# A change to a kernel

A Trainium2 kernel in raw Bass. Each change is traced through the code before it is run; then its result is given, and at the end why.

## The inputs

The reference program's inputs, by name, type and shape:

~~~text
x: float32 [2500, 512]
src: int32 [40000]
dst: int32 [40000]
edge_type_10: int32 [40000]
edge_weight: float32 [40000]
L0_gnn_Wq: float32 [2, 512, 512]
L0_gnn_bq: float32 [2, 512]
L0_gnn_Wk: float32 [2, 512, 512]
L0_gnn_bk: float32 [2, 512]
L0_gnn_Wv: float32 [2, 512, 512]
L0_gnn_bv: float32 [2, 512]
L0_gnn_Ws: float32 [2, 512, 512]
L0_gnn_bs: float32 [2, 512]
L0_gnn_W1: float32 [512, 1024]
L0_gnn_b1: float32 [1024]
L0_gnn_W2: float32 [1024, 512]
L0_gnn_b2: float32 [512]
L0_gnn_ln_g: float32 [512]
L0_gnn_ln_b: float32 [512]
~~~

## The kernel

This version passes the check below. Parts that the changes do not touch are left out, as marked.

~~~python
import concourse.bass as bass
from concourse import mybir
from contextlib import ExitStack
F32 = mybir.dt.float32
F32R = mybir.dt.float32r
U8 = mybir.dt.uint8
BF16 = mybir.dt.bfloat16
I32 = mybir.dt.int32
ALU = mybir.AluOpType
ACT = mybir.ActivationFunctionType
AX = mybir.AxisListType
P = 128
NODES, EDGES, C, HEADS, LAYERS = 2500, 40000, 512, 8, 2
HID = 2 * C
D = C // HEADS
# ... lines 16 to 18 left out
ROWS = BLOCKS * P
TPS = 2
# ... lines 21 to 23 left out
FINE = FINE_ROWS + BLOCKS - 1
FINE_GROUPS = -(-FINE // P)
FINE_TABLE = FINE_GROUPS * P
SCORE_STEPS = -(-FINE // TPS)
STEPS = SCORE_STEPS
TILES = STEPS * TPS
# ... lines 30 to 33 left out
HALF = 8
TAIL = SCORE_STEPS % HALF
BODY = 2 * HALF
USES = BODY + 1
HALVES = -(-STEPS // HALF)
LISTED = HALVES * HALF
MIXED = -(-STEPS // BODY)
LONE = BLOCKS + BLOCKS % 2
RING, V_RING = HALF, BODY
# ... lines 43 to 46 left out
HOT_STEPS, HOTS = 2, 4
# ... lines 48 to 57 left out
BIG = 1e30
PAD_DST = 1 << 20
EPS = 1e-5
assert TILES == FINE and LISTED * TPS <= SCORED and LONE // TPS <= STEPS // BODY
assert SCORED <= FINE_TABLE and SCORED == -(-SCORE_STEPS // HALF) * HALF * TPS
# ... lines 63 to 66 left out
class Phase:
    def __init__(self, nc, stack, tag):
        self.nc, self.stack, self.tag, self.sems = nc, stack, tag, []
    def sb(self, name, shape, dt=F32):
        return self.stack.enter_context(self.nc.sbuf_tensor(f"{self.tag}_{name}", shape, dt))
    def ps(self, name, shape):
        return self.stack.enter_context(self.nc.psum_tensor(f"{self.tag}_{name}", shape, F32))
    def sem(self, name):
        self.sems.append(self.nc.alloc_semaphore(f"{self.tag}_{name}"))
        return self.sems[-1]
# ... lines 77 to 79 left out
def chain(eng, sem):
    count = [0]
    def link(ins):
        count[0] += 1
        ins.then_inc(sem, 1)
        eng.wait_ge(sem, count[0])
# ... lines 86 to 92 left out
        ph = Phase(nc, stack, "const")
# ... lines 94 to 118 left out
def first_keys(nc, k):
    with ExitStack() as stack:
        ph = Phase(nc, stack, "keys0")
# ... lines 122 to 131 left out
        split_at = (w_k, k.wq, k.w_v, k.w_skip)
        bias_rows = (k.bq, k.bv, k.bs)
        half = lambda i: slice(i * KC // 2, (i + 1) * KC // 2)
# ... lines 135 to 137 left out
        count, start = ph.sb("count", [P, BLOCKS + 1]), ph.sb("start", [P, BLOCKS + 1])
        start_i, stop = ph.sb("start_i", [P, BLOCKS + 1], I32), ph.sb("stop", [P, BLOCKS])
        rows_i = ph.sb("rows_i", [P, BLOCKS], I32)
        first, size, begins, ends_at = (ph.sb(n, [P, BLOCKS]) for n in ("first", "size", "begins", "ends_at"))
        share, share_first, share_begins, share_ends = (ph.sb(n, [P, 2, BLOCKS]) for n in
                                                        ("share", "share_first", "share_begins", "share_ends"))
        passed, rank, place, order = (ph.sb(n, [P, BLOCKS]) for n in ("passed", "rank", "place", "order"))
        pairs, pairs_i = ph.sb("pairs", [P, 1]), ph.sb("pairs_i", [P, 1], I32)
        before, sizes_before = ph.sb("before", [P, BLOCKS, BLOCKS]), ph.sb("sizes_before", [P, 2, BLOCKS, BLOCKS])
# ... lines 147 to 209 left out
        MIXED_GROUP = P // TPS // BODY
# ... lines 211 to 214 left out
        with nc.Block(no_gpsimd_drain=True) as block:
            @block.sync
            def _(sp):
# ... lines 218 to 225 left out
                for b in range(BLOCKS):
# ... lines 227 to 241 left out
                    sp.dma_start(k.k_d[b * P:(b + 1) * P, :], k_out[:, b % KS, :]).then_inc(k_stored[b % KS], 16)
# ... lines 243 to 261 left out
            def _(pool):
                pool.wait_ge(w_hi, 1)
                nc.gpsimd.tensor_tensor(k.wq[1][:], raw[:, 1], k.wq[0][:].bitcast(F32), ALU.subtract).then_inc(w_lo, 1)
                nc.gpsimd.memset(k.edge[:], 0.0).then_inc(edge_cleared, 1)
                pool.wait_ge(rows_known, 1)
                for g in range(FINE_GROUPS):
                    at = bass.IndirectOffsetOnAxis(ap=row_i[1][:, g:g + 1], axis=0)
                    nc.gpsimd.indirect_dma_start(fine_src_i[:, g, :], None,
                                                 k.src.rearrange("r (t e) -> (r t) e", e=P), at).then_inc(fine_in, 16)
                    nc.gpsimd.indirect_dma_start(fine_dst_i[:, g, :], None,
                                                 k.dst.rearrange("(r e) -> r e", e=P), at).then_inc(fine_in, 16)
                pool.wait_ge(rows_known, 2)
                for g in range(FINE_GROUPS):
                    at = bass.IndirectOffsetOnAxis(ap=row_i[0][:, g:g + 1], axis=0)
                    nc.gpsimd.indirect_dma_start(src_i[:, g, :], None,
                                                 k.src.rearrange("r (t e) -> (r t) e", e=P), at).then_inc(edges_in, 16)
                    nc.gpsimd.indirect_dma_start(sdst_i[:, g, :], None,
# ... lines 279 to 287 left out
            def _(pe):
                def turn(b):
# ... lines 290 to 296 left out
                def turn_tables():
# ... lines 298 to 301 left out
                    for which, table in enumerate((fine_src, key)):
                        for g in range(FINE_GROUPS):
                            last = nc.tensor.transpose(fine_pair(which, g), table[:, g, :], k.ident[:])
                    last.then_inc(tables_turned, 1)
                def turn_steps():
# ... lines 307 to 309 left out
                    for i in range(2):
                        for g in range(FINE_GROUPS):
# ... lines 312 to 314 left out
                            nc.tensor.matmul(mixed_ps[:, i, g * m:(g + 1) * m], of_entry[0][:, g, i:i + 1],
                                             k.ident[:, 1:P:TPS * BODY], start=True, stop=True)
                    for which, table in enumerate((src_f, local)):
                        for g in range(FINE_GROUPS):
                            last = nc.tensor.transpose(pair(which, g), table[:, g, :], k.ident[:])
# ... lines 320 to 339 left out
                turn(0)
                turn(1)
# ... lines 342 to 346 left out
                for b in range(1, BLOCKS):
                    if b + 1 < BLOCKS:
                        turn(b + 1)
# ... lines 350 to 353 left out
                    if b == 1:
                        pe.wait_ge(counted, 1)
                        nc.tensor.matmul(small[:, 0:BLOCKS + 1], k.ones[:], count[:], start=True, stop=True).then_inc(summed, 1)
# ... lines 357 to 365 left out
            def _(act):
# ... lines 367 to 381 left out
                def take_sources():
                    act.wait_ge(tables_turned, 1)
                    for g in range(FINE_GROUPS):
                        at = listed(g, SCORED)
                        last = nc.scalar.copy(k.src_t[:, at], fine_pair(0, g)[:, 0:at.stop - at.start])
# ... lines 387 to 390 left out
                def take_step_sources():
                    act.wait_ge(steps_turned, 1)
                    for g in range(FINE_GROUPS):
                        at = listed(g, SCORED)
                        nc.scalar.copy(k.step_src[:, at], pair(0, g)[:, 0:at.stop - at.start])
# ... lines 396 to 426 left out
            def _(dve):
# ... lines 428 to 447 left out
                def count_below(first, stop):
                    for b in range(first, stop):
                        last = v.tensor_scalar(below[:, b, :], dst_f[:], float(b * P), 0.0, ALU.is_lt, ALU.add,
                                               accum_out=count[:, b:b + 1])
                    return last
                SHIFT = P.bit_length() - 1
                def sizes():
# ... lines 455 to 460 left out
                    link(v.tensor_copy(first[:], rows_i[:]))
# ... lines 462 to 464 left out
                    link(v.tensor_tensor(size[:], stop[:], first[:], ALU.subtract))
# ... lines 466 to 494 left out
                def tiles_of_places():
# ... lines 496 to 498 left out
                    v.tensor_tensor(of_block[1][:, 1, :], first[:], begins[:], ALU.subtract)
# ... lines 500 to 502 left out
                def lone_tiles():
# ... lines 504 to 507 left out
                    v.tensor_copy(share_first[:, 1], first[:])
                    link(v.tensor_tensor(share[:, 0], size[:], share[:, 1], ALU.subtract))
                    v.tensor_tensor(share_first[:, 0], first[:], share[:, 1], ALU.add)
# ... lines 511 to 522 left out
                def entries_of_steps():
                    m = TPS * BODY
# ... lines 525 to 538 left out
                def rows_of_steps():
# ... lines 540 to 544 left out
                    link(v.tensor_tensor(sizes_before[:, 0, 0, :], begins[:], first[:], ALU.subtract))
# ... lines 546 to 679 left out
                    if 1 <= b < BLOCKS - 1:
                        low_part(b + 1)
                    take_keys(b)
                    between(b)
        ph.give_back()
def side_product(nc, out, xt, w, bias, ones, c, n):
    if c == KC:
        return nc.tensor.matmul(out, ones, bias, start=False, stop=True)
    a, b = ((0, 0), (0, 1), (1, 0))[n]
# ... lines 689 to 708 stand in the diff
        for turn in range(turns):
            gather_half(turns * it + turn, turn, it)
    for turn in range(halves % turns):
        gather_half(halves // turns * turns + turn, turn, halves // turns)
    if steps % HALF:
        gather_half(halves, halves % turns, halves // turns, steps % HALF)
def score(nc, k, layer):
    with ExitStack() as stack:
        ph = Phase(nc, stack, f"score{layer}")
# ... lines 718 to 721 left out
        rows = in_work(RING * TPS * C).rearrange("p (r t n) -> p r t n", t=TPS, n=C)
        prod = in_work(PRODS * TPS * C).rearrange("p (r t n) -> p r t n", t=TPS, n=C)
        index = in_work(2 * HALF * TPS).bitcast(I32).rearrange("p (q n) -> p q n", q=2)
# ... lines 725 to 739 left out
        gathered_before = [layer * -(-(SCORE_STEPS - r) // RING) for r in range(RING)]
        first_index, index_ready = ph.sem("first_index"), ph.sem("index_ready")
        asked = ph.sem("asked")
        local_in = [ph.sem(f"local_in{i}") for i in range(LOCALS)]
        squared, hot_ready, q_ready = ph.sem("squared"), ph.sem("hot_ready"), ph.sem("q_ready")
        multiplied, dve_summed = ph.sem("multiplied"), ph.sem("dve_summed")
# ... lines 746 to 748 left out
        v_product, v_done, v_stored = ph.sem("v_product"), ph.sem("v_done"), ph.sem("v_stored")
        skip_product, skip_done, skip_stored = ph.sem("skip_product"), ph.sem("skip_done"), ph.sem("skip_stored")
        if later:
            w_raw_in = [ph.sem("w_raw_in0"), ph.sem("w_raw_in1")]
            w_hi, w_lo = ph.sem("w_hi"), ph.sem("w_lo")
            matrices, split_at = (k.Wv, k.Ws), (k.w_v, k.w_skip)
        FULL = (BLOCKS - 1) // 2
        PAIRS = HALF // HOT_STEPS
        assert FULL * 2 + 1 == BLOCKS - 1 and SCORE_STEPS == BLOCKS * HALF + TAIL and TAIL % HOT_STEPS == 0 and 2 < TAIL < HALF
# ... lines 758 to 765 stand in the diff
                for s in range(EARLY):
                    for t in range(TPS):
                        at = bass.IndirectOffsetOnAxis(ap=k.step_src[:, s * TPS + t:s * TPS + t + 1], axis=0)
                        nc.gpsimd.indirect_dma_start(k.v_ring[:, s, t, :], None, k.v_d, at).then_inc(k.v_in[s], 16)
            @block.sync
            def _(sp):
                def load_local(pair, slot):
                    sp.dma_start(local[:, slot, :], k.local_d[bass.ds(sp.snap(pair * PAIR), PAIR)].partition_broadcast(P)
                                 ).then_inc(local_in[slot], 16)
# ... lines 775 to 789 left out
                def run_half(half, q, skip_before, place, next_place, now_base):
# ... lines 791 to 803 left out
                    if place is not None:
                        node = first_node(place)
                        sp.wait_ge(v_done, half + 2)
                        sp.dma_start(k.v_d[bass.ds(node, P), :], v_out[:]).then_inc(v_stored, 16)
# ... lines 808 to 827 left out
                sp.dma_start(k.v_d[bass.ds(node, P), :], v_out[:]).then_inc(v_stored, 16)
                run_half(1, 1, 1, 2, 3, True)
                with sp.Fori(1, FULL) as it:
# ... lines 831 to 843 left out
            def _(pe):
                pe.sem_inc(q_ready, RING)
                def product(item, u, half):
                    which, i = item // SIDE, item % SIDE
                    c, n = (KC, 0) if i == SIDE - 1 else (i // 3, i % 3)
                    out, w, done = ((new_q, k.wq, q_product), (new_v, k.w_v, v_product), (new_skip, k.w_skip, skip_product))[which]
# ... lines 850 to 862 left out
                def body(it, sides):
                    for h in range(len(sides)):
                        half = 2 * it + h
                        u = 1 - h
                        items = {"all": range(OUTS * SIDE), "rest": range(SIDE, OUTS * SIDE), None: ()}[sides[h]]
                        for s in range(HALF if len(sides) == 2 else TAIL):
                            n = BODY * it + HALF * h + s
                            if s * TPS % HALF == 0:
                                places = eight_values(nc, mybir.EngineType.PE, k.place_row, HALF * TPS * half + s * TPS, BLOCKS - 1)
                            if s % HOT_STEPS == 0:
                                pe.wait_ge(hot_ready, PAIRS * half + s // HOT_STEPS + 1)
                            if s == Q_BY and sides[h] == "all":
                                pe.wait_ge(q_split, half + 2)
                            pe.wait_ge(multiplied, n + RING - 1)
                            for t in range(TPS):
                                parts = q[:, bass.ds(places[s * TPS % HALF + t] * (2 * C), 2 * C)]
                                e = (s % HOT_STEPS * TPS + t) * P
                                for part in range(2):
                                    last = nc.tensor.matmul(q_ps[s % 2][:, t, :], hot[:, s // HOT_STEPS % 2, e:e + P],
                                                            parts[:, part * C:(part + 1) * C], start=part == 0, stop=part == 1)
                            last.then_inc(q_ready, 1)
                            for i in range(s * PER_STEP, (s + 1) * PER_STEP):
                                if i < len(items):
                                    if i == 0:
                                        pe.wait_ge(xt_in[u], 16 * (it + h + 1))
                                    product(items[i], u, half)
                pe.wait_ge(xt_in[0], 16)
                for i in range(SIDE):
                    c, n = (KC, 0) if i == SIDE - 1 else (i // 3, i % 3)
                    last = side_product(nc, new_q[:], xt[:, 0], k.wq, k.bias[0:2, :], k.ones[0:2, :].bitcast(F32R), c, n)
                last.then_inc(q_product, 1)
                pe.wait_ge(q_split, 1)
                with pe.Fori(0, FULL) as it:
                    body(it, ("all", "all"))
                body(FULL, ("all", "rest"))
                body(FULL + 1, (None,))
            @block.vector
            def _(dve):
                def multiply(step, s, times):
                    dve.wait_ge(k.k_in[s % RING], 16 * TPS * (gathered_before[s % RING] + times))
                    dve.wait_ge(q_ready, step)
                    dve.wait_ge(dve_summed, step)
                    nc.vector.tensor_tensor(prod[:, s % PRODS], q_ps[s % 2][:], rows[:, s % RING], ALU.mult
                                            ).then_inc(multiplied, 1)
                def add_up(n, step, s):
                    dve.wait_ge(multiplied, step)
                    nc.vector.tensor_reduce(
                        k.edge[:, bass.ds(n * TPS + 1, TPS), :],
                        prod[:, s % PRODS].rearrange("p t (h d) -> p t h d", d=D), AX.X, ALU.add
# ... lines 912 to 920 left out
                sources = k.src_t
                dve.sem_inc(index_ready, 1)
                dve.sem_inc(multiplied, RING)
                dve.sem_inc(dve_summed, PRODS + RING)
# ... lines 925 to 931 left out
                def body(it, sides, weights=False):
                    for h in range(len(sides)):
                        half = 2 * it + h
                        n = BODY * it + HALF * h
                        ends = len(sides) == 1
                        steps = TAIL if ends else HALF
                        step = None
                        for s in range(steps):
                            before, step = step, dve.snap(n + (s + RING + 1))
                            multiply(step, s, half + 1)
                            if s == 0 and not ends:
                                nc.vector.tensor_copy(index[:, 1 - h, :], sources[:, bass.ds((half + 1) * HALF * TPS, HALF * TPS)]
                                                      ).then_inc(index_ready, 1)
                            if weights and h == 0 and s in (0, 2):
                                weight_low(s // 2)
                            if s > 0:
                                add_up(n + s - 1, before, s - 1)
                            if s == 1 and sides[h][0]:
                                take_skip(half)
                            if s == 3 and sides[h][1]:
                                q_low(half + 1)
                        add_up(n + steps - 1, step, steps - 1)
                q_low(0)
                body(0, ((False, True), (True, True)), later)
                with dve.Fori(1, FULL) as it:
                    body(it, ((True, True), (True, True)))
                body(FULL, ((True, True), (True, False)))
                body(FULL + 1, ((True, False),))
            @block.scalar
            def _(act):
# ... lines 962 to 968 left out
                def one_hot(pair, part, slot, times):
                    act.wait_ge(local_in[part], 16 * times)
                    nc.scalar.activation(hot[:, slot, :], local[:, part, :], ACT.Square, bias=k.iota_col[:, 0:1], scale=-1.0
                                         ).then_inc(squared, 1)
                    act.wait_ge(squared, pair + 1)
                    nc.scalar.activation(hot[:, slot, :], hot[:, slot, :].bitcast(F32), ACT.Relu, bias=k.ones[:, 0:1], scale=-1.0
# ... lines 975 to 985 left out
                def body(it, sides, weights=False):
                    ends = len(sides) == 1
                    for s in range(TAIL if ends else BODY):
                        half = 2 * it + s // HALF
                        n = BODY * it + s
                        if s % HOT_STEPS == HOT_STEPS - 1 and not (ends and s >= TAIL - 2 * HOT_STEPS + 1):
                            ahead = s % HALF // HOT_STEPS + 2
                            act.wait_ge(multiplied, n + RING + 1)
                            one_hot(PAIRS * half + ahead, ahead % LOCALS, ahead % 2, half + ahead // LOCALS + 1)
                        if weights and s == 0:
                            weight_high(1)
                        if s % HALF == 2 and sides[s // HALF][0]:
                            q_hi(half + 1)
                        if s % HALF == (6 if sides[s // HALF][0] else 3) and sides[s // HALF][1]:
                            take_v(half)
                if later:
                    body(0, ((True, True), (True, True)), True)
                with act.Fori(1 if later else 0, FULL) as it:
                    body(it, ((True, True), (True, True)))
                body(FULL, ((True, True), (False, True)))
                body(FULL + 1, ((False, False),))
    return ph
def soften_collect(nc, k, layer, scored):
    more = layer + 1 < LAYERS
    with ExitStack() as stack:
        ph = Phase(nc, stack, f"coll{layer}")
        ph.sb("rows_room", [P, V_RING, TPS, C])
        rows = k.v_ring
# ... lines 1014 to 1017 left out
        TURNS = 2 * V_RING // HALF
        index = ph.sb("index", [P, TURNS, HALF * TPS], I32)
# ... lines 1020 to 1029 left out
        with ExitStack() as early:
            fwd, bwd = (early.enter_context(nc.sbuf_tensor(f"coll{layer}_{n}", [P, SLOTS], F32)) for n in ("fwd", "bwd"))
        if more:
# ... lines 1033 to 1042 left out
            matrices, split_at = (k.Wk, k.Wq), (w_k, k.wq)
# ... lines 1044 to 1047 left out
        n_sums = 2 if more else 3
        sums = [banks[:, 2 * i:2 * i + 2, 0:AGG // 2] for i in range(n_sums)]
        sum_slots = [u % n_sums for u in range(USES)]
        def uses_since(u):
            return next(d for d in range(1, USES + 1) if sum_slots[(u - d) % USES] == sum_slots[u])
        def uses_before(half):
            return USES * (half // 2) + half % 2 * (HALF + 1)
        out_ps, xt_ps = [banks[:, 4, :], banks[:, 5, :]], banks[:, 6, :]
        e_ps = banks[:, 7, 0:2 * HALF * TPS * HEADS].rearrange("p (u t h) -> p u t h", u=2, h=HEADS)
        iota_ps = banks[:, 7, 512 - P:512]
        sorted_out, turned, minus_known = ph.sem("sorted_out"), ph.sem("turned"), ph.sem("minus_known")
        PIECES = (range(0, 8), range(8, CT))
        ends_ready, ends_turned = ph.sem("ends_ready"), ph.sem("ends_turned")
        carry_ready, carry_turned = ph.sem("carry_ready"), ph.sem("carry_turned")
        first_met, max_known, others_in = ph.sem("first_met"), ph.sem("max_known"), ph.sem("others_in")
        less_max, raised, back, steps = ph.sem("less_max"), ph.sem("raised"), ph.sem("back"), ph.sem("steps")
# ... lines 1064 to 1069 stand in the diff
        hot_ready, ev_dve, ev_act = ph.sem("hot_ready"), ph.sem("ev_dve"), ph.sem("ev_act")
        squared = ph.sem("squared")
        summed, added = ph.sem("summed"), ph.sem("added")
        e_taken, e_placed = ph.sem("e_taken"), ph.sem("e_placed")
        if more:
            raw_in = [ph.sem("raw_in0"), ph.sem("raw_in1")]
            w_hi, w_lo = ph.sem("w_hi"), ph.sem("w_lo")
            rows_in, rows_high, rows_split, rows_put = (ph.sem(n) for n in ("rows_in", "rows_high", "rows_split", "rows_put"))
            skip_in, x_steps, x_ready, x_turned = (ph.sem(n) for n in ("skip_in", "x_steps", "x_ready", "x_turned"))
            hi_ready, lo_ready, product, k_taken = (ph.sem(n) for n in ("hi_ready", "lo_ready", "product", "k_taken"))
# ... lines 1080 to 1085 stand in the diff
            pure = (j + 1) * (TILES - lone) // (BLOCKS * TPS)
            return pure + next(n for n in range(lone // TPS + 1) if n == lone // TPS or BODY * n - n >= pure)
        assert all(steps_by(j, lone) <= HALF * (j + READY) for j in range(BLOCKS - 1) for lone in range(0, LONE + 1, TPS))
        assert all(BODY * (j // 2) < HALF * (j + READY) for j in range(BLOCKS))
        scores = k.edge[:, 1:SCORED + 1, :].rearrange("p (c g) h -> p g c h", g=CT)
        flat = lambda x: x[:].rearrange("p h c -> p (h c)")
        flip = lambda x: x[:, ::-1]
        QUART = 4
        QUARTS = -(-CT // QUART)
        back_bank = lambda n: big[:, n % 4 * 512:(n % 4 + 1) * 512]
        BY_ACT = QUARTS - 4
        def quarter(n):
            m = min(QUART, CT - n * QUART)
            return (scores[:, n * QUART:n * QUART + m],
                    back_bank(n)[:, 0:m * P].rearrange("p (g c h) -> p g c h", g=m, h=HEADS))
        def wait_from(eng, sem, count):
            if not isinstance(count, int) or count > 0:
                eng.wait_ge(sem, count)
        def node_block(eng, j):
            return eng.value_load(order_up[0:1, bass.ds(j, 1)], min_val=0, max_val=BLOCKS - 1)
# ... lines 1106 to 1114 stand in the diff
                for i in range(2):
                    sp.dma_start(others[i][:], k.others_d[i]).then_inc(others_in, 16)
                def load(half, turn):
                    sp.dma_start(index[:, turn, :], k.step_src[:, bass.ds(half * n, n)]).then_inc(index_in[turn], 16)
                def load_when_free(half, turn, times=None):
                    count = USES + uses_before(turn - (TURNS - 1))
                    sp.wait_ge(ev_dve, count if times is None else 2 * USES * times + count)
                    load(half, turn % TURNS)
                def load_raw(m, i):
# ... lines 1124 to 1136 left out
                def store_k(j, u):
                    node = first_node(j)
                    sp.wait_ge(k_taken, j + 1)
                    sp.dma_start(k.k_d[bass.ds(node, P), :], k_out[:, u, :]).then_inc(k_stored[u], 16)
                def blocks_in(half, turn, times=None):
                    if times is not None:
                        load_when_free(half + (TURNS - 1), turn + TURNS - 1, times)
                    elif half + TURNS - 1 < HALVES:
                        load_when_free(half + TURNS - 1, half + TURNS - 1)
                    store_xt(half - (READY + 1), (turn + READY + 1) % 2)
                    if times is not None or half >= READY + 2:
                        store_k(half - (READY + 2), (turn + READY) % 2)
                    load_skip(half - (READY - 1))
                for turn in range(TURNS - 1):
                    sp.sem_inc(index_in[turn], 16)
                sp.wait_ge(first_index, 1)
                load(TURNS - 1, TURNS - 1)
                if not more:
                    with sp.Fori(1, HALVES // TURNS) as it:
                        for turn in range(TURNS):
                            load_when_free(TURNS * it + turn, turn, it)
                    for half in range(HALVES // TURNS * TURNS, HALVES):
                        load_when_free(half, half)
                else:
# ... lines 1161 to 1179 left out
                    with sp.Fori(1, 4) as it:
                        for turn in range(4):
                            blocks_in(4 * it + turn, turn, it)
# ... lines 1183 to 1193 left out
            def _(pe):
# ... lines 1195 to 1222 left out
                def turn(j):
# ... lines 1224 to 1237 left out
                def body(it, turns, products, n_steps=BODY):
                    for s in range(n_steps):
                        h = s // HALF
                        if s % HOT_STEPS == 0:
                            pe.wait_ge(hot_ready, BODY // HOT_STEPS * it + s // HOT_STEPS + 1)
                        step = pe.snap(USES * it + (s + 2 + USES))
                        pe.wait_ge(ev_dve, step)
                        pe.wait_ge(ev_act, step)
                        for t in range(TPS):
                            u = t if s == 0 else s + 1
                            if s == 0 or t == 0:
                                if s > 0 and uses_since(u) == n_sums:
                                    pe.wait_ge(added, step)
                                else:
                                    pe.wait_ge(added, USES * it + (u + 1 + USES + n_sums - uses_since(u)))
                            m = hot[:, s // HOT_STEPS % HOTS, (s % HOT_STEPS) * TPS + t, :]
                            for part in range(2):
                                last = nc.tensor.matmul(sums[sum_slots[u]][:, part, :], m,
                                                        ev[:, s % EVS, t, part * AGG // 2:(part + 1) * AGG // 2],
                                                        start=s == 0 or t == 0, stop=s == 0 or t == TPS - 1)
                            if s == 0 or t == TPS - 1:
                                last.then_inc(summed, 1)
                        if products[h]:
                            each = 2 if n_steps == BODY else -(-SIDE // n_steps)
                            key_product(2 * it + h - (READY + 1), (h + READY + 1) % 2,
                                        range(each * (s % HALF), min(each * (s % HALF) + each, SIDE)))
                        if turns[h] and s % HALF == 5:
                            turn(2 * it + h - READY)
                if not more:
                    with pe.Fori(0, LOOPS) as it:
                        body(it, (False, False), (False, False))
                    body(LOOPS, (False,), (False,), LAST_STEPS)
                else:
                    body(0, (False, False), (False, False))
                    body(1, (True, True), (False, True))
                    body(2, (True, True), (True, True))
                    with pe.Fori(3, LOOPS) as it:
                        body(it, (True, True), (True, True))
                    body(LOOPS, (True,), (True,), LAST_STEPS)
                    key_product(BLOCKS - 2, 0, range(SIDE - KC))
                    turn(BLOCKS - 1)
# ... lines 1279 to 1281 left out
            def _(dve):
                dve.sem_inc(ev_dve, USES)
                link = chain(dve, steps)
                v = nc.vector
                scan = lambda out, flags, data, first: v.tensor_tensor_scan(out, flags, data, first, ALU.add, ALU.max)
# ... lines 1287 to 1292 left out
                first = -BIG
                for n, piece in enumerate(PIECES):
                    at = slice(piece[0] * P, (piece[-1] + 1) * P)
                    dve.wait_ge(turned, n + 1)
                    link(scan(fwd[:, at], before[:, at], big[:, at], first))
                    first = fwd[:, at.stop - 1:at.stop]
# ... lines 1299 to 1327 left out
                        v.scalar_tensor_tensor(bwd[:, at], others[1][:, at], carry_col[:, 1:2], bwd[:, at], ALU.add, ALU.max
                                               ).then_inc(max_known, 1)
                def one_hot(pair, slot):
                    n = HOT_STEPS * TPS
                    nc.vector.tensor_tensor(hot[:, slot], iota_ps.unsqueeze(1).to_broadcast([P, n, P]),
                                            local_now[:, bass.ds(pair * n, n)].unsqueeze(2).to_broadcast([P, n, P]),
                                            ALU.is_equal).then_inc(hot_ready, 1)
                def place_e(half, u):
                    dve.wait_ge(e_taken, half + 1)
                    nc.vector.tensor_copy(e_ps[:, u], e_now[:, u]).then_inc(e_placed, 1)
# ... lines 1338 to 1347 stand in the diff
                    return k.work[:, bass.ds(node_block * AGG, AGG)]
                def add(it, u, own):
                    at = block_sums(own).rearrange("p (b n) -> p b n", b=2)
                    dve.wait_ge(summed, USES * it + (u + EVS + 1))
                    dve.wait_ge(added, USES * it + (u + USES + n_sums))
                    nc.vector.tensor_tensor(at, at, sums[sum_slots[u]], ALU.add).then_inc(added, 1)
                def weight_low(m, i):
                    dve.wait_ge(w_hi, 2 * m + i + 1)
                    hi, lo = (part[:, half_rows(i)] for part in split_at[m])
                    v.tensor_tensor(lo, raw[:, i], hi.bitcast(F32), ALU.subtract).then_inc(w_lo, 1)
# ... lines 1358 to 1360 left out
                def assemble(j, own, part):
# ... lines 1362 to 1366 left out
                    elif part == 1:
                        dve.wait_ge(x_steps, 3 * j + 2)
                        wait_from(dve, x_turned, j)
                        v.tensor_tensor(x[:].rearrange("p (h d) -> p h d", h=HEADS), sums_at.rearrange("p (h d) -> p h d", h=HEADS),
                                        inv[:].unsqueeze(2).to_broadcast([P, HEADS, D]), ALU.mult).then_inc(x_steps, 1)
# ... lines 1372 to 1379 left out
                dve.sem_inc(added, USES + n_sums)
                if more:
# ... lines 1382 to 1394 left out
                def body(it, blocks, weights, n_steps=BODY):
                    last = n_steps < BODY
                    for s in range(n_steps):
                        n = BODY * it + s
                        h, at = s // HALF, s % HALF
                        if not (last and s >= n_steps - 2):
                            weigh(n + 2, (s + 2) % BODY, it + (s + 2) // V_RING + 1, 2 * it + (s + 2) // HALF)
                        if at == 0:
                            owners = eight_values(nc, mybir.EngineType.DVE, k.block_row, n, BLOCKS - 1)
                        if s == 0:
                            add(it, 0, owners[0])
                            add(it, 1, dve.value_load(k.mixed_block[0:1, bass.ds(it, 1)], min_val=0, max_val=BLOCKS - 1))
                        else:
                            add(it, s + 1, owners[at])
                        if at == 5 and not last:
                            place_e(2 * it + h + 1, 1 - h)
                        if weights and at in (2, 4):
                            weight_low(h, at // 2 - 1)
                        if weights and s == 6:
                            rows_low()
                        if blocks[h]:
                            j = 2 * it + h - READY
                            if at == 1:
                                dve.wait_ge(added, USES * it + (uses_before(h) + USES + n_sums))
                                own = node_block(dve, j)
                                assemble(j, own, 0)
                            if at in (2, 3):
                                assemble(j, own, at - 1)
# ... lines 1423 to 1429 stand in the diff
                    body(0, (False, False), True)
                    body(1, (True, True), False)
                    with dve.Fori(2, LOOPS) as it:
                        body(it, (True, True), False)
                    body(LOOPS, (True,), False, LAST_STEPS)
                    j = BLOCKS - 1
                    dve.wait_ge(added, USES * LOOPS + LAST_STEPS + 1 + USES + n_sums)
                    own = node_block(dve, j)
                    for part in range(3):
# ... lines 1439 to 1441 left out
            def _(act):
                act.sem_inc(ev_act, USES)
# ... lines 1444 to 1447 left out
                def other_entry(body):
                    return act.value_load(k.mixed_score[0:1, bass.ds(body, 1)], min_val=0, max_val=SCORED)
                first_entries, first_other = entries(0), other_entry(0)
                for n in range(QUARTS + 1):
                    if n < QUARTS:
                        at = slice(n * QUART * P, min((n + 1) * QUART, CT) * P)
                        act.wait_ge(less_max, n + 1)
                        nc.scalar.activation(bwd[:, at], big[:, at], ACT.Exp, scale=float(D) ** -0.5).then_inc(raised, 1)
# ... lines 1456 to 1465 left out
                def one_hot(pair, it, s):
                    if s > 1:
                        act.wait_ge(summed, USES * it + (s + EVS))
                    else:
                        act.wait_ge(summed, USES * it + EVS)
                    slot, n = (s // HOT_STEPS + HOTS - 1) % HOTS, HOT_STEPS * TPS
                    for i in range(n):
                        ins = nc.scalar.activation(hot[:, slot, i, :], k.iota_row[:], ACT.Square, bias=local_now[:, bass.ds(pair * n + i, 1)], scale=-1.0)
                    ins.then_inc(squared, 1)
                    act.wait_ge(squared, pair - (HOTS - 2))
                    nc.scalar.activation(hot[:, slot], hot[:, slot], ACT.Relu, bias=k.ones[:, 0:1], scale=-1.0).then_inc(hot_ready, 1)
# ... lines 1477 to 1491 left out
                def body(it, highs, takes, weights, n_steps=BODY):
                    last = n_steps < BODY
                    for s in range(n_steps):
                        h, at = s // HALF, s % HALF
                        half = 2 * it + h
                        if at == 0:
                            act.wait_ge(e_taken, half + 1)
                        act.wait_ge(summed, USES * it + (s + EVS - 2 if s >= EVS else s + EVS - 3))
                        nc.scalar.activation(ev[:, s % EVS, :, C:AGG], e_now[:, h, at * TPS:(at + 1) * TPS, :], ACT.Copy
                                             ).then_inc(ev_act, 2 if s == 0 else 1)
                        pair = s // HOT_STEPS
                        if s % HOT_STEPS == HOT_STEPS - 1 and not (last and pair + HOTS - 1 >= n_steps // HOT_STEPS):
                            one_hot(BODY // HOT_STEPS * it + (pair + HOTS - 1), it, s)
                        if at == 1 and not last:
                            wait_from(act, e_placed, half)
                            next_entries = entries(half + 1)
                        if 1 <= at <= 4 and not last:
                            for i in (2 * at - 2, 2 * at - 1):
                                if h == 1 and i == 0:
                                    take_two(next_entries[0], other_entry(it + 1))
                                else:
                                    take_e(1 - h, i, next_entries[i])
                        if weights and at in (1, 3):
                            weight_high(h, at // 2)
                        if weights and s == 5:
                            rows_up()
                        if highs[h] and at == 0:
                            high_part(half - (READY + 1), (h + READY + 1) % 2, 16 * (it - 2 + h))
                        if takes[h] and at == 2:
                            take_k(half - (READY + 2), (h + READY) % 2, 16 * (it - 2))
# ... lines 1522 to 1528 left out
                if not more:
                    with act.Fori(0, LOOPS) as it:
                        body(it, none, none, False)
                    body(LOOPS, none, none, False, LAST_STEPS)
                else:
                    body(0, none, none, True)
                    body(1, (False, True), none, False)
                    body(2, (True, True), (True, True), False)
                    with act.Fori(3, LOOPS) as it:
                        body(it, (True, True), (True, True), False)
                    body(LOOPS, (True,), (True,), False, LAST_STEPS)
# ... lines 1540 to 1546 left out
        if more:
            ph.give_back(scored)
def finish(nc, k):
    GB = 4
    GROUPS = BLOCKS // GB
    GN = GB * P
    ZS = 4
    with ExitStack() as stack:
        ph = Phase(nc, stack, "mlp")
# ... lines 1556 to 1594 left out
        with nc.Block() as block:
            @block.sync
            def _(sp):
                def load_skip(g):
                    if g > 0:
                        sp.wait_ge(skip_free, g)
                    rows = k.skip_d[LAYERS - 1][g * GN:(g + 1) * GN, :]
                    sp.dma_start(skip[:], rows.rearrange("(i p) c -> p i c", p=P)).then_inc(skip_in, 16)
                def load_enc(g):
                    if g > 0:
                        sp.wait_ge(enc_free, g)
                    rows = k.x[g * GN:(g + 1) * GN, :]
                    sp.dma_start(enc[:], rows.rearrange("(i p) c -> p i c", p=P)).then_inc(enc_in, 16)
                def store(b):
                    sp.wait_ge(out_ready, b + 1)
                    rows = min(P, NODES - b * P)
                    sp.dma_start(k.out[b * P:b * P + rows, :], z[0:rows, b % ZS, :]).then_inc(stored[b % ZS], 16)
# ... lines 1612 to 1666 left out
            def _(dve):
# ... lines 1668 to 1679 left out
                def first_norms(g):
                    par = g % 2
                    group = k.work[:, GB * g * AGG:GB * (g + 1) * AGG].rearrange("p (i n) -> p i n", n=AGG)
                    by_head = lambda t: t.rearrange("p i (h d) -> p i h d", d=D)
# ... lines 1684 to 1689 left out
                    after(mark(v.tensor_tensor(by_head(y[:, par]), by_head(group[:, :, 0:C]),
                                               inv[:].unsqueeze(3).to_broadcast([P, GB, HEADS, D]), ALU.mult)))
# ... lines 1692 to 1844 left out
            def _(pe):
                def turn(g, i):
# ... lines 1847 to 1892 left out
                for i in range(GB):
                    turn(0, i)
                for g in range(GROUPS):
                    hidden(g)
                    for i in range(GB):
                        result(g, i)
                        if g + 1 < GROUPS and i in (1, 2):
                            turn(g + 1, 2 * i - 2)
                            turn(g + 1, 2 * i - 1)
def graph_attention(nc, x, src, dst, Wq, bq, Wk, bk, Wv, bv, Ws, bs, W1, b1, W2, b2, ln_g, ln_b, out):
# ... lines 1903 to 1906 left out
    k.k_d, k.v_d = (nc.dram_tensor(n, [ROWS, C], F32).ap() for n in ("k_rows", "v_rows"))
    k.skip_d = [nc.dram_tensor(f"skip_rows{layer}", [ROWS, C], F32).ap() for layer in range(LAYERS)]
# ... lines 1909 to 1912 left out
    with ExitStack() as stack:
        ph = Phase(nc, stack, "all")
# ... lines 1915 to 1918 left out
        with ExitStack() as graph:
            gr = Phase(nc, graph, "graph")
            k.src_t, k.place_row = gr.sb("src_t", [P, SCORED], I32), gr.sb("place_row", [1, SCORED], I32)
            k.step_src, k.local_t = gr.sb("step_src", [P, SCORED], I32), gr.sb("local_t", [P, SCORED], U8)
# ... lines 1923 to 1927 left out
            k.wq = [gr.sb(f"wq_{part}", [P, KC, C], F32R) for part in ("hi", "lo")]
            k.bias = gr.sb("bias", [P, C], F32R)
            k.k_in = [gr.sem(f"k_in{i}") for i in range(RING)]
            k.v_in = [gr.sem(f"v_in{i}") for i in range(V_RING)]
            k.marks_out, k.fresh_in = gr.sem("marks_out"), gr.sem("fresh_in")
            k.edge = gr.sb("edge", [P, SCORED + 2, HEADS])
            for layer in range(LAYERS):
                with ExitStack() as weights:
                    of_layer = Phase(nc, weights, f"layer{layer}")
                    with ExitStack() as early:
                        k.v_ring = early.enter_context(nc.sbuf_tensor(f"v_ring{layer}", [P, V_RING, TPS, C], F32))
# ... lines 1939 to 1946 left out
def kernel(**inputs):
# ... lines 1948 to 1960 left out
    args = {n: nc.dram_tensor(f"in_{n}", a.shape, mybir.dt.from_np(a.dtype), kind="ExternalInput").ap()
# ... lines 1962 to 1966 left out
~~~

## The check

Each version is built for the chip and then run in the instruction-level simulator with its race detector on. The run must end, and the outputs must be finite and agree with the reference within bounds. A version can fail by a data race, a semaphore race, a deadlock, NaN or inf, wrong values, a read of memory that it has not written, or a refusal by the build. The simulator fills memory that was never written with NaN and refuses most reads of bytes that still belong to an earlier tile. The race detector takes semaphore waits and drains, with what follows from them, as order. Queue order serves between TensorE's matmuls and transposes, except in the row-tile case below; on another engine it does not order a compute instruction's write after an earlier compute instruction's read, whatever the distance. It also counts as data races, when nothing orders them, two engines on one PSUM bank and 32-partition quadrant, reads included; two matmuls from different row tiles of one tiling mode into one bank and quadrant; and two Pool instructions in which different Q7 cores both read or both write the same 16 partitions, the cores being counted from each operand's start partition. A wait on an engine's compute instruction covers its earlier compute instructions. Most reads of SBUF or PSUM bytes last written under another tensor's name are refused, padding included.

## Change 1, to the kernel above

~~~diff
--- before.py
+++ after.py
@@ -689,20 +689,22 @@
     return nc.tensor.matmul(out, xt[:, a, c, :], w[b][:, c, :], start=c == 0 and n == 0, stop=False)
 def gather_rows(nc, k, pool, table, rows, sources, index, held, first_index, wait_index, asked, arrived, rows_used, used, steps, begun=0):
     n = HALF * TPS
-    ring = len(arrived)
-    turns = 2 * ring // HALF
+    turns = index.shape[1]
     halves = steps // HALF
     nc.gpsimd.tensor_copy(index[:, 0:held, :], sources[:, 0:held * n].rearrange("p (h n) -> p h n", n=n)).then_inc(first_index, 1)
     pool.wait_ge(first_index, 1)
     def gather_half(half, turn, times, n_steps=HALF):
         wait_index(half, turn, times)
         for s in range(n_steps):
-            pool.wait_ge(rows_used, used(half, turn, times, s))
+            count = used(half, turn, times, s)
+            if not isinstance(count, int) or count > 0:
+                pool.wait_ge(rows_used, count)
             pool.sem_inc(asked, 1)
-            slot = (HALF * turn + s) % ring
+            first = isinstance(half, int)
             for t in range(TPS):
                 at = bass.IndirectOffsetOnAxis(ap=index[:, turn, s * TPS + t:s * TPS + t + 1], axis=0)
-                nc.gpsimd.indirect_dma_start(rows[:, slot, t, :], None, table, at).then_inc(arrived[slot], 16)
+                nc.gpsimd.indirect_dma_start(rows(HALF * turn + s, first)[:, t, :], None, table, at
+                                             ).then_inc(arrived(HALF * turn + s, first), 16)
     for turn in range(begun, turns if begun else 0):
         gather_half(turn, turn, 0)
     with pool.Fori(1 if begun else 0, halves // turns) as it:
@@ -758,8 +760,8 @@
         with nc.Block(no_gpsimd_drain=True) as block:
             @block.gpsimd
             def _(pool):
-                gather_rows(nc, k, pool, k.k_d, rows, k.src_t[:], index, 1, first_index,
-                            lambda half, turn, times: pool.wait_ge(index_ready, half + 1), asked, k.k_in, multiplied, lambda half, turn, times, s: HALF * half + s + 1, SCORE_STEPS)
+                gather_rows(nc, k, pool, k.k_d, lambda n, first: rows[:, n % RING], k.src_t[:], index, 1, first_index,
+                            lambda half, turn, times: pool.wait_ge(index_ready, half + 1), asked, lambda n, first: k.k_in[n % RING], multiplied, lambda half, turn, times, s: HALF * half + s + 1, SCORE_STEPS)
                 pool.wait_ge(v_stored, 16 * (BLOCKS + 1))
                 pool.wait_ge(v_product, BLOCKS)
                 pool.wait_ge(skip_product, BLOCKS)
@@ -1064,6 +1066,7 @@
         e_act, e_dve, cleared = ph.sem("e_act"), ph.sem("e_dve"), ph.sem("cleared")
         gathered_before = [layer * -(-(STEPS - r) // V_RING) for r in range(V_RING)]
         first_index = ph.sem("first_index")
+        head_in = [ph.sem(f"head_in{i}") for i in range(0 if more else 4)]
         index_in = [ph.sem(f"index_in{i}") for i in range(TURNS)]
         asked = ph.sem("asked")
         tables_up = ph.sem("tables_up")
@@ -1080,6 +1083,18 @@
             xt_stored, k_stored = ([ph.sem(f"{n}{u}") for u in range(2)] for n in ("xt_stored", "k_stored"))
         LOOPS = STEPS // BODY
         LAST_STEPS = STEPS % BODY
+        HEAD = 0 if more else 4
+        def in_head(n, first):
+            return first and V_RING <= n < V_RING + HEAD
+        def slot_of(n, first):
+            return n % V_RING if first and n < V_RING else (n - HEAD) % V_RING
+        def slot_rows(n, first):
+            if in_head(n, first):
+                i = n - V_RING
+                return k.wq[i // 2][:, i % 2 * TPS:(i % 2 + 1) * TPS, :].bitcast(F32)
+            return rows[:, slot_of(n, first)]
+        def arrival(n, first):
+            return head_in[n - V_RING] if in_head(n, first) else k.v_in[slot_of(n, first)]
         READY = 2
         assert HALVES == 2 * LOOPS + 1 == BLOCKS - 1 + READY and LAST_STEPS < HALF and LAST_STEPS % HOT_STEPS == 0
         def steps_by(j, lone):
@@ -1106,9 +1121,15 @@
         with nc.Block(no_gpsimd_drain=True) as block:
             @block.gpsimd
             def _(pool):
-                gather_rows(nc, k, pool, k.v_d, rows, k.step_src[:], index, TURNS - 1, first_index,
-                            lambda half, turn, times: pool.wait_ge(index_in[turn], 16 * (times + 1)), asked, k.v_in, ev_dve,
-                            lambda half, turn, times, s: 2 * USES * times + uses_before(turn) + s + 2 - turn % 2, STEPS, 1)
+                def weighed(half, turn, times, s):
+                    at = 2 * USES * times + uses_before(turn) + s + 2 - turn % 2
+                    if isinstance(half, int) and half * HALF + s >= V_RING and half * HALF + s < 2 * V_RING + HEAD:
+                        n = half * HALF + s - V_RING - HEAD
+                        at = 0 if n < 0 else USES + USES * (n // BODY) + n % BODY + 2
+                    return at
+                gather_rows(nc, k, pool, k.v_d, slot_rows, k.step_src[:], index, TURNS - 1, first_index,
+                            lambda half, turn, times: pool.wait_ge(index_in[turn], 16 * (times + 1)), asked, arrival, ev_dve,
+                            weighed, STEPS, 1)
             @block.sync
             def _(sp):
                 n = HALF * TPS
@@ -1338,10 +1359,16 @@
                 def weigh(n, s, times, half):
                     if s % HALF == 0:
                         dve.wait_ge(e_placed, half + 1)
-                    dve.wait_ge(k.v_in[s % V_RING], 16 * TPS * (gathered_before[s % V_RING] + times))
+                    first = isinstance(n, int) and n < 2 * V_RING
+                    at = n if first else s
+                    if in_head(at, first):
+                        dve.wait_ge(head_in[at - V_RING], 16 * TPS)
+                    else:
+                        slot = slot_of(at, first)
+                        dve.wait_ge(k.v_in[slot], 16 * TPS * (gathered_before[slot] + times - (s < HEAD and not first)))
                     nc.vector.tensor_tensor(
                         ev[:, s % EVS, :, 0:C].rearrange("p t (h d) -> p t h d", d=D),
-                        rows[:, s % V_RING].rearrange("p t (h d) -> p t h d", d=D),
+                        slot_rows(at, first).rearrange("p t (h d) -> p t h d", d=D),
                         e_ps[:, s // HALF, s % HALF * TPS:(s % HALF + 1) * TPS, :].unsqueeze(3).to_broadcast([P, TPS, HEADS, D]),
                         ALU.mult).then_inc(ev_dve, 2 if s == 0 else 1)
                 def block_sums(node_block):
@@ -1423,7 +1450,9 @@
                             if at == 7 or s == n_steps - 1:
                                 low_part(j, (h + READY) % 2)
                 if not more:
-                    with dve.Fori(0, LOOPS) as it:
+                    body(0, (False, False), False)
+                    body(1, (False, False), False)
+                    with dve.Fori(2, LOOPS) as it:
                         body(it, (False, False), False)
                     body(LOOPS, (False,), False, LAST_STEPS)
                 else:
~~~

### Trace

1. The diff, in order.
 - `gather_rows`: `turns` becomes `index.shape[1]`. The `rows_used` wait is skipped for an integer count of 0. `rows` and `arrived` become functions of `(HALF * turn + s, first)`, with `first = isinstance(half, int)`.
 - `score`: passes `rows[:, n % RING]` and `k.k_in[n % RING]` as functions.
 - `soften_collect` semaphores: four `head_in`, only when `more` is false.
 - `soften_collect` helpers: `HEAD`, `in_head`, `slot_of`, `slot_rows`, `arrival`. Four steps may land in `k.wq`.
 - Pool call: a new wait count, `weighed`.
 - `weigh` on Vector: new slot, semaphore and count.
 - Vector loop for the last layer: bodies 0 and 1 are peeled, and `Fori` starts at 2.

2. Constants. NODES 2500 gives BLOCKS 20. `HALVES == 2 * LOOPS + 1 == BLOCKS - 1 + READY` gives HALVES 21 and LOOPS 10. FINE_ROWS is in a line left out. With 313 rows of 128 edges, FINE is 332 and STEPS 166, so TAIL = LAST_STEPS = 6. The asserts need an even TAIL above 2 and below 8, so 4 is the only other value. KC is 4, V_RING 16, BODY 16, USES 17, TURNS 4.

3. `turns`. In score, `index` is rearranged with `q=2`, so `turns` is 2, and the old value was 2*8//8 = 2. In collect, `index` has TURNS = 4, and the old value was 2*16//8 = 4. Both are the same.

4. Score gather. Slots are (8*turn+s) % 8 as before. The tail call has integer half 20 and `first` True, but these functions ignore `first`. Counts 8*half+s+1 are always positive. Nothing changes there.

5. Head rows. `k.wq[i // 2][:, i % 2 * TPS:(i % 2 + 1) * TPS, :].bitcast(F32)` is [P, 2, 512], the shape of a ring slot. i = 0..3 covers both tensors once, in four disjoint pieces of 2 of the 4 KC rows. Is `k.wq` still wanted? In the last collect, its printed use as a split target stands under `if more:`. Its last printed readers are the PE products in the previous score block. The new writes are in the next block, and Vector reads them only after `head_in` reaches 32 (two DMAs of 16). Shape and first writer are in order.

6. Does the new count protect the ring at the start? Vector raises `ev_dve` by 17 first, then 2 for s = 0 and 1 otherwise, so step m finished means 17 + 17*(m//16) + m%16 + 2.
 - Steps 8..15: count 10 + s, at most 17, met by the initial credit.
 - Steps 16..19: count 0, no wait, own buffers.
 - Step 20: n = 0, count 19, step 0 finished; slot (20-4)%16 = 0, which step 0 used. Step 31: step 11 finished, slot 11.
 - Step 32 is in the `Fori`: count 34+2 = 36, step 16 finished; slot 12, last used by step 12. Covered.
 - Step 36: count 40, step 20 finished; slot 0, last used by step 20. Covered.
 With HEAD = 0 (first layer), step 16 gives 19, as in the old formula 17*1+2.

7. Do the Vector waits agree at first? Body 0, s = 14 calls `weigh(16, 0, ...)`: `in_head`, waits `head_in[0]` at 32. Step 20: slot 0, times 2, no subtraction; arrivals from steps 0 and 20. Step 32 comes from body 1, s = 14, with n the integer 32, so `first` is False: slot (0-4)%16 = 12, times 3 less 1 = 2; arrivals from 12 and 32. Step 36: slot 0, times 3; arrivals 0, 20, 36. A middle trip, step 84 (s = 4): slot 0, times 6; arrivals 0, 20, 36, 52, 68, 84. All agree. The peeled bodies are what keeps n an integer here.

8. Index slots. The reload of `index[0]` for half 4 waits 34+17+uses_before(-3) = 34+17-25 = 26, which is step 7 finished. Weighing a step still follows the arrival of its rows, hence the reading of its index. This closes.

9. The end of the gather. `halves` is 166//8 = 20. The `Fori(1, 5)` handles halves 4..19, with `half` an expression in `it` and `first` False. Then
 `if steps % HALF: gather_half(halves, halves % turns, halves // turns, steps % HALF)`
 is `gather_half(20, 0, 5, 6)`. Is `first` False here, as the ring shift needs? `halves` is a Python int, so `isinstance(half, int)` is True. n passed on is HALF*0 + s = 0..5. `slot_of(n, True)` takes `n % V_RING if first and n < V_RING`, so steps 160..165 go to slots 0..5 with `k.v_in[0..5]`, unshifted.

10. What Vector expects. In body 9, s = 14 calls weigh for step 160 with s = 0: `first` False, slot 12, times 9+1+1 = 11, less 1 = 10. Slot 12 received steps 12, 32, 48, 64, 80, 96, 112, 128, 144: nine. Layer 0 gave it steps 12, 28, ..., 156, ten in all, equal to `gathered_before[12]` = -(-(154)//16) = 10. The tenth arrival of this layer never comes. Vector would stop at step 160 for ever, unless something fails sooner.

11. Is the misplaced write ordered against the current user of its slot? Slot 0 holds step 148, since (148-4)%16 = 0. The tail count for step 160 is 2*17*5 + 0 + 0 + 2 = 172; half*HALF = 160 is past 2*V_RING+HEAD, so `weighed` leaves it alone. Step 144 finished is 17+153+0+2 = 172. So Pool issues the write of `rows[:, 0]` once step 144 is weighed, while step 148, which reads `rows[:, 0]`, is four steps later. Its finished value is 176, and Pool waits for that only ahead of step 164.
 Pool also has no wait on the arrival of step 148's own DMAs, so two DMA writes to slot 0 are unordered. The Trainium skill's page on DMA says that DMAs on one queue or engine are not ordered and that the completion semaphore is the ordering available. The same holds for step 161 against 149 in slot 1. With TAIL 4 the same overlap arises.

12. Semaphores. `k.v_in[0]` receives the increments of step 160 while Vector's wait for step 148 may still be pending, so the wait could be met by mixed increments. This is a second reading of the same fault. It arises as the misplaced DMAs complete, after their writes. The first layer has HEAD 0, where both formulas give slot s, so its tail is sound.

13. Weighing. Certain on every schedule: the last layer's tail goes to slots 0..5 instead of 12..15, 0, 1. The first thing met is the write to slot 0 for step 160, unordered with step 148's DMA write and Vector read. Next is the mixed counting on `v_in[0]`. Last is the stop on `v_in[12]`, reached only once Vector gets to step 160. The forecast is a data race in the last layer's collect, with the deadlock behind it.

Verdict before the run: it fails with a data race (chance of passing: 3 in 100).

### Result

The version failed with a data race.

~~~text
RaceCondition: Single-core race (core 0)
WRITE(v_ring1) without proper synchronization with prior op WRITE(v_ring1) that updates graph_v_in0 to 656, but this WRITE only waited on graph_v_in0 >= 640. Both are SDMA packets (numbered per (queue, engine) ring, over the whole run, in the order their producers registered them): prior is packets on SWDGE queue 0 (qPoolDynamic) engines 0,1,2,3,4,5,6,7,8,9,10,11,12,13,14,15 (#1304 on engine 0); current is packets on SWDGE queue 0 (qPoolDynamic) engines 0,1,2,3,4,5,6,7,8,9,10,11,12,13,14,15 (#1328 on engine 0): same ring (engine 0), but no packet from #1304 up to (not including) #1328 carries  [cut]
Prior Instruction I-13164 :  PL DMACopy out=[dt.float32@v_ring1_set:[[16384, 128], [1, 512]]] in=[dt.float32@v_rows_set:[[512, 2560], [1, 512]], dt.int32@coll1_index_set+40:[[64, 128], [1, 1]], R[Pool_last_index_13162]] queue=qPoolDynamic mode=Copy oob_is_err=True cce_op=AluOpType.bypass single_packet=False ant_dge_precooked=False  update:S[graph_v_in0]+=16
Current Instruction I-13286 :  PL DMACopy out=[dt.float32@v_ring1_set:[[16384, 128], [1, 512]]] in=[dt.float32@v_rows_set:[[512, 2560], [1, 512]], dt.int32@coll1_index_set:[[64, 128], [1, 1]], R[Pool_last_index_13284]] queue=qPoolDynamic mode=Copy oob_is_err=True cce_op=AluOpType.bypass single_packet=False ant_dge_precooked=False  update:S[graph_v_in0]+=16
~~~

## Trying a fix

Steps 9 and 11 found this fault. The prior write, at `coll1_index_set+40` (turn 2, s 4), is step 148 raising `graph_v_in0` to 656; the current one, at offset 0, is tail step 160, knowing only 640. `first` must be true only for halves below `turns`.

~~~diff
--- before.py
+++ after.py
@@ -701,5 +701,5 @@
                 pool.wait_ge(rows_used, count)
             pool.sem_inc(asked, 1)
-            first = isinstance(half, int)
+            first = isinstance(half, int) and half < turns
             for t in range(TPS):
                 at = bass.IndirectOffsetOnAxis(ap=index[:, turn, s * TPS + t:s * TPS + t + 1], axis=0)
~~~

Half 20 now gets `first` False, so steps 160 to 165 go to slots 12 to 15, 0 and 1. Count 172 covers step 144, the last user of slot 12, and `v_in[12]` receives its tenth arrival. Halves 1 to 3 stay `first`, and score ignores the flag. `weighed` and `weigh` already bound their own integer tests. The remaining risk is a fault after the tail, such as the reuse of `k.wq` memory in lines left out; the printed counts close. Chance of passing: 90 in 100.

The patched version passed the check.

The run confirms that sending steps 160 to 165 to slots 12 to 15, 0 and 1 ends the race, and that nothing behind it fails the check; the patched version was not run on a chip. The patch cures the fault. It adds no wait and gives up no overlap: the four head steps and the shifted ring stay. The printed code shows no other place to mend.

## Why change 1 failed

The rule is in the message and in the Trainium skill on DMA: a write after an earlier DMA's write is ordered by a wait on the completion, not by the queue. In the passing kernel the unshifted ring put steps 144 and 160 both in slot 0, so the count 172 was enough. A chip would be harmed: nothing holds step 160's rows back until step 148 is read, and Vector's tenth arrival on `v_in[12]` in this layer never comes (not run).

The trace in hindsight. The forecast was right, and by the true cause: steps 9 and 11 decide the case, and they hold. The result settles that the DMA pair on slot 0 is met first. The mixed counting of step 12 and the stop of step 10 were not run; the patched version has neither, since its tail uses slots 12 to 15, 0 and 1. Step 2 guessed `FINE_ROWS` from left-out lines, though the tail call and its integer index do not depend on it. Step 5 rested on the printed readers of `k.wq` alone; the patched version's pass bears it out.

To carry over. When a change shifts a ring's slots after the first trips and picks the mapping by whether an index is a Python int, trace the unrolled tail after the loop, whose index is an int too, and compare its slot and wait with the slot's last user.
